# A change to a kernel

A Trainium2 kernel in Tile for eight cores. Each change is traced through the code before it is run; then its result is given, and at the end why.

## The inputs

From the reference program:

~~~python
kernel_name = 'mk_seq_preln_d1_jaxref_r4_c894bc'
~~~

The reference program's inputs, by name, type and shape, before any split over the cores:

~~~text
L0_attn_x: bfloat16 [4, 2048, 256]
L0_attn_wq: bfloat16 [256, 256]
L0_attn_bq: bfloat16 [256]
L0_attn_wk: bfloat16 [256, 256]
L0_attn_bk: bfloat16 [256]
L0_attn_wv: bfloat16 [256, 256]
L0_attn_bv: bfloat16 [256]
L0_attn_wo: bfloat16 [256, 256]
L0_attn_bo: bfloat16 [256]
L0_ffn_Wg: bfloat16 [8, 256, 256]
L0_ffn_Wu: bfloat16 [8, 256, 256]
L0_ffn_Wd: bfloat16 [8, 256, 256]
L0_ffn_Wr: bfloat16 [256, 8]
L0_ffn_temperature: bfloat16 [1]
~~~

## The kernel

This version passes the check below. Parts that the changes do not touch are left out, as marked.

~~~python
from concourse import bass, mybir
F32 = mybir.dt.float32
BF16 = mybir.dt.bfloat16
I32 = mybir.dt.int32
ALU = mybir.AluOpType
ACTF = mybir.ActivationFunctionType
ENG = mybir.EngineType
GOLDEN_CENTER = 0.36787944117144233
GOLDEN_LOWER = 0.5 - 0.28768207245178085
GOLDEN_UPPER = 0.5
def input_shard_spec():
    return {"L0_attn_x": (("core_a", "core_b"), None, None)}
MANUAL = {ENG.PE, ENG.DVE, ENG.Activation, ENG.Pool}
class Kern:
    CHUNKS = ((0, 256), (256, 256), (512, 256), (768, 128), (896, 128))
    WARM = 10
    KEEP = 600
    SPILL = 5
    LAG = 2
    def __init__(self, tc, ins, outs):
# ... lines 21 to 27 stand in the diff
        x = ins["L0_attn_x"]
        g = nc.gpsimd
        self.pid = nc.partition_id()
        self.par = self.pid % 2
        def load(name, shape, src, eng=None):
            t = cp.tile(shape, BF16, name=name)
            (eng or nc.sync).dma_start(out=t[:], in_=src)
            return t
        w2 = lambda n: ins["L0_attn_" + n][:, :].rearrange("(k p) n -> p k n", p=128)
        row = lambda n: ins["L0_attn_" + n][:].rearrange("(o n) -> o n", o=1)
        xin = lambda c: x[0, 512 * c:512 * (c + 1), :].rearrange("(j p) d -> p j d", p=128)
        xs0 = cp.tile([128, 4, 256], BF16, name="x0")
        for h, e in ((0, nc.sync), (1, nc.scalar)):
            e.dma_start(out=xs0[:, 2 * h:2 * h + 2, :], in_=xin(0)[:, 2 * h:2 * h + 2, :])
        self.x_sb = [xs0]
        self.wraw, self.brow = {}, {}
        self.wraw["wk"] = load("wk", [128, 2, 256], w2("wk"), nc.scalar)
        self.wraw["wq"] = load("wq", [128, 2, 256], w2("wq"), nc.sync)
        self.brow["bk"] = load("bk", [1, 256], row("bk"))
        self.brow["bq"] = load("bq", [1, 256], row("bq"))
        self.wraw["wv"] = load("wv", [128, 2, 256], w2("wv"), nc.sync)
        self.bvb = load("bvb", [128, 256], ins["L0_attn_bv"][:].partition_broadcast(128))
        for c in (1, 2, 3):
            self.x_sb.append(load(f"x{c}", [128, 4, 256], xin(c)))
        self.bob = load("bob", [128, 256], ins["L0_attn_bo"][:].partition_broadcast(128))
        self.tb = load("tb", [128, 1], ins["L0_ffn_temperature"][:].partition_broadcast(128))
        self.xo = cp.tile([128, 8, 256], BF16, name="xo")
        for i in range(8):
            nc.sync.dma_start(out=self.xo[:, i, :], in_=x[0, bass.ds(self.par + 256 * i, 128, step=2), :])
        self.wo = load("wo", [128, 2, 256], w2("wo"))
        self.wr = load("wr", [128, 2, 8], ins["L0_ffn_Wr"][:, :].rearrange("(k p) n -> p k n", p=128))
        self.wg = cp.tile([128, 8, 2, 256], BF16, name="wg")
        self.wu = cp.tile([128, 8, 2, 256], BF16, name="wu")
        self.wd = cp.tile([128, 8, 2, 256], BF16, name="wd")
        for e2 in range(4):
            for t, n in ((self.wg, "Wg"), (self.wu, "Wu"), (self.wd, "Wd")):
                nc.sync.dma_start(out=t[:, 2 * e2:2 * e2 + 2, :, :],
                                  in_=ins["L0_ffn_" + n][2 * e2:2 * e2 + 2, :, :].rearrange("e (k p) n -> p e k n", p=128))
        self.ident = cp.tile([128, 128], BF16, name="ident")
        g.memset(self.ident[:], 1.0)
        g.affine_select(out=self.ident[:], in_=self.ident[:], compare_op=ALU.is_equal, fill=0.0,
                        base=0, pattern=[[-1, 128]], channel_multiplier=1)
        self.mhalf = cp.tile([128, 4], F32, name="mhalf")
        g.memset(self.mhalf[:], -0.5)
        one = cp.tile([1, 1], BF16, name="one")
        nc.vector.memset(one[:], 1.0)
        act = cp.tile([1, 1], F32, name="act")
        nc.scalar.activation(out=act[:], in_=one[:], func=ACTF.Exp)
        self.wpad, self.bias = {}, {}
        brow = {}
        for n in ("wk", "wq"):
            w = cp.tile([128, 2, 16, 32], BF16, name=n + "p")
            (nc.vector if n == "wk" else g).memset(w[:].bitcast(I32), 0)
            self.wpad[n] = w
        for n in ("bk", "bq"):
            b = cp.tile([1, 16, 32], BF16, name=n + "p")
            g.memset(b[:].bitcast(I32), 0)
            brow[n] = b
        for n in ("wk", "wq"):
            nc.scalar.copy(self.wpad[n][:, :, :, 0:16], self.wraw[n][:].rearrange("p k (h i) -> p k h i", i=16))
        pt = self.ps.tile([128, 512], F32, name="pbias", tag="gu")
        for m, n in enumerate(("bk", "bq")):
            nc.scalar.copy(brow[n][:, :, 0:16], self.brow[n][:].rearrange("p (h i) -> p h i", i=16))
            bf = brow[n][:].rearrange("p h i -> p (h i)")
            for q in range(4):
                nc.tensor.matmul(pt[:, 4 * m + q:4 * m + q + 1], bf[:, 128 * q:128 * (q + 1)], one[:], start=True, stop=True)
            for k in range(2):
                nc.tensor.matmul(pt[:, 8 + 2 * m + k:9 + 2 * m + k], self.brow[n][:, 128 * k:128 * (k + 1)], one[:], start=True, stop=True)
        bs = cp.tile([128, 12], F32, name="bs")
        nc.scalar.copy(bs[:], pt[:, 0:12])
        self.bias = {"bk": bs[:, 0:4], "bq": bs[:, 4:8], "uk": bs[:, 8:10], "uq": bs[:, 10:12]}
    def init_v(self, c):
        g = self.nc.gpsimd
        g.memset(self.V[c][:].bitcast(I32), 0)
        g.memset(self.V[c][:, :, :, 16:17], 1.0)
    def init_kq(self, c):
        for q in range(4):
            self.nc.gpsimd.memset(self.QT[q][c][:].bitcast(I32), 0)
            self.nc.gpsimd.memset(self.KT[q][c][:].bitcast(I32), 0)
    def setup_mask(self):
        nc, cp = self.nc, self.const
# ... lines 109 to 115 left out
        g.tensor_copy(parf[:], two[:, bass.ds(nc.gpsimd.partition_id() % 2, 1)])
        itf = cp.tile([128, 64], F32, name="itf")
        g.tensor_copy(itf[:], it[:])
        self.mask = cp.tile([128, 2, 2, 64], BF16, name="mask")
        for a in range(2):
            for b in range(2):
                g.tensor_scalar(out=self.mask[:, a, b, :], in0=itf[:], scalar1=parf[:, 0:1], scalar2=0.0, op0=ALU.add, op1=ALU.is_ge)
    def bias_xo(self, i):
        self.nc.gpsimd.tensor_add(self.xo[:, i, :], self.xo[:, i, :], self.bob[:])
    def setup3(self):
        nc, cp = self.nc, self.const
        tf = cp.tile([128, 1], F32, name="tf")
        tb = self.tb
        nc.vector.tensor_copy(tf[:], tb[:])
        self.tinv = cp.tile([128, 1], F32, name="tinv")
        nc.vector.reciprocal(self.tinv[:], tf[:])
        nc.vector.tensor_scalar(out=self.tinv[:], in0=self.tinv[:], scalar1=0.5, scalar2=None, op0=ALU.mult)
    def ln_stats(self, src, n, name):
        nc, wp = self.nc, self.small
        st = wp.tile([128, n, 6], F32, name=name + "st")
        mv = wp.tile([128, n, 2], F32, name=name + "mv")
        for j in range(n):
            nc.vector.bn_stats(out=st[:, j, :], in_=src(j))
        for j in range(n):
            nc.vector.bn_aggr(out=mv[:, j, :], in_=st[:, j, :])
        v = wp.tile([128, n], F32, name=name + "v")
        nc.gpsimd.tensor_scalar(out=v[:], in0=mv[:, :, 1], scalar1=1.0, scalar2=1e-5, op0=ALU.mult, op1=ALU.add)
        r = wp.tile([128, n], F32, name=name + "r")
        nc.gpsimd.tensor_tensor(out=r[:], in0=v[:], in1=self.mhalf[:, 0:n], op=ALU.pow)
        return mv, r
    def mm(self, out, lhsT, rhs, start, stop, **kw):
        m = lhsT.shape[-1]
        for r in range(0, m, 32):
            self.nc.tensor.matmul(out[r:r + 32], lhsT[:, r:r + 32], rhs, start=start, stop=stop, **kw)
        self.cols += rhs.free_size()
    def tr(self, out, in_):
        for r in range(0, in_.shape[-1], 32):
            self.nc.tensor.transpose(out[r:r + 32], in_[:, r:r + 32], self.ident[:])
        self.cols += 128
    def ln_apply(self, src, dst, mv, r, n):
        for j in range(n):
            self.nc.vector.tensor_scalar(out=dst[:, j, :], in0=src(j), scalar1=mv[:, j, 0:1], scalar2=r[:, j:j + 1],
                                         op0=ALU.subtract, op1=ALU.mult)
    def proj0(self):
        nc = self.nc
        z = self.zero = self.const.tile([128, 512], BF16, name="zero")
        nc.vector.memset(z[:].bitcast(I32), 0)
        w = self.psd.tile([128, 2, 256], F32, name="pd")
        for _ in range(self.WARM):
            self.mm(w[:].rearrange("p a b -> p (a b)"), self.ident[:], z[:], True, True)
        x = self.x_sb[0]
        xn = self.work.tile([128, 4, 256], BF16, name="xn")
        st = [self.ln_stats(lambda j: x[:, 2 * h + j, :], 2, "l1") for h in range(2)]
        pts = [self.ps.tile([128, 2, 256], BF16, name="ptr", tag="gu") for h in range(2)]
        for h in range(2):
            mv, r = st[h]
            self.ln_apply(lambda j: x[:, 2 * h + j, :], xn[:, 2 * h:2 * h + 2], mv, r, 2)
            for t in range(2):
                for k in range(2):
                    self.tr(pts[h][:, k, 128 * t:128 * (t + 1)], xn[:, 2 * h + t, 128 * k:128 * (k + 1)])
        nc.scalar.copy(self.xnT[0][:, :, 0:256], pts[0][:])
        nc.vector.tensor_copy(self.xnT[0][:, :, 256:512], pts[1][:])
        wk = self.wpad["wk"][:].rearrange("p k h i -> p k (h i)")
        wq = self.wpad["wq"][:].rearrange("p k h i -> p k (h i)")
        def kq_k(g, eng):
            pk = self.ps.tile([128, 512], F32, name="pk", tag="gu")
            for k in range(2):
                self.mm(pk, wk[:, k, 128 * g:128 * (g + 1)], self.xnT[0][:, k, :], k == 0, k == 1)
            if eng is nc.scalar:
                nc.scalar.activation(out=self.KT[g][0][:], in_=pk[:], func=ACTF.Identity, bias=self.bias["bk"][:, g:g + 1], scale=1.0)
            else:
                nc.vector.tensor_scalar(out=self.KT[g][0][:], in0=pk[:], scalar1=self.bias["bk"][:, g:g + 1], scalar2=None, op0=ALU.add)
        def kq_q(g):
            pq = self.ps.tile([128, 256], F32, name="pq", tag="gu")
            for k in range(2):
                nc.tensor.matmul(pq[:], wq[:, k, 128 * g:128 * (g + 1)], self.xnT[0][:, k, bass.ds(self.par, 256, step=2)], start=(k == 0), stop=(k == 1))
            nc.vector.tensor_scalar(out=self.QT[g][0][:], in0=pq[:], scalar1=self.bias["bq"][:, g:g + 1], scalar2=None, op0=ALU.add)
        kq_k(0, nc.scalar)
        kq_q(0)
        V = self.v_pieces(0)
        return [lambda: kq_k(1, nc.vector), lambda: kq_q(1), V[0], V[1],
                lambda: kq_k(2, nc.vector), lambda: kq_q(2), lambda: kq_k(3, nc.vector), lambda: kq_q(3)]
    def v_pieces(self, c):
        nc = self.nc
        def p_v(h):
            def f():
                pv = self.ps.tile([128, 2, 256], F32, name="pv", tag="gu")
                for jj in range(2):
                    j = 2 * h + jj
                    for k in range(2):
                        self.mm(pv[:, jj, :], self.xnT[c][:, k, 128 * j:128 * (j + 1)], self.wraw["wv"][:, k, :], k == 0, k == 1)
                nc.vector.tensor_tensor(out=self.V[c][:, 2 * h:2 * h + 2, :, 0:16], in0=pv[:].rearrange("p j (h i) -> p j h i", i=16),
# ... lines 208 to 227 stand in the diff
                    self.tr(pt[:, k, 128 * j:128 * (j + 1)], xn[:, j, 128 * k:128 * (k + 1)])
            nc.vector.tensor_copy(self.xnT[c][:], pt[:])
        def spread(dst, src, h):
            for g in range(2):
                for r in range(4):
                    nc.sync.dma_start(out=dst[2 * h + g][c][32 * r:32 * r + 16, :], in_=src[64 * g + 16 * r:64 * g + 16 * r + 16, :])
        def p_k(h):
            def f():
                pk = self.ps.tile([128, 512], F32, name="pk", tag="gu")
                for k in range(2):
                    self.mm(pk, self.wraw["wk"][:, k, 128 * h:128 * (h + 1)], self.xnT[c][:, k, :], k == 0, k == 1)
                ku = self.work.tile([128, 512], BF16, name="ku")
                nc.vector.tensor_scalar(out=ku[:], in0=pk[:], scalar1=self.bias["uk"][:, h:h + 1], scalar2=None, op0=ALU.add)
                spread(self.KT, ku, h)
            return f
        def p_q(h):
            def f():
                pq = self.ps.tile([128, 256], F32, name="pq", tag="gu")
                for k in range(2):
                    nc.tensor.matmul(pq[:], self.wraw["wq"][:, k, 128 * h:128 * (h + 1)], self.xnT[c][:, k, bass.ds(self.par, 256, step=2)], start=(k == 0), stop=(k == 1))
                qu = self.work.tile([128, 256], BF16, name="qu")
# ... lines 249 to 255 stand in the diff
            res = [([(d, 0, 256), (d + 1, 64, 0), (d + 3, 192, 192)], 512, ((0, 1), (192, 2))), ([(d + 2, 128, 0)], 128, ((0, 1),))]
        else:
            extra = [(j, 0, 192 + n * i) for i, j in enumerate(range(d - d % 4, d))]
            res = [([(d, 0, 64), (d + 1, 64, 0)] + extra, 192 + n * len(extra), ((0, 2),))]
            d -= d % 4
        m = 512 // n
        for j in range(0, d, m):
            res.append(([(j + i, 0, n * i) for i in range(m)], 512, ()))
        return res
    def later(self, n, f):
        self.due.append([n, f])
    def run_due(self):
        for d in self.due:
            d[0] -= 1
        now = [f for n, f in self.due if n <= 0]
        self.due = [d for d in self.due if d[0] > 0]
        for f in now:
            f()
    def attn(self):
        nc = self.nc
        seq = []
        for c, (q0, nq) in enumerate(self.CHUNKS):
            for g in range(4):
                ps = self.pairs(q0, nq)
                done = 0
                tot = sum(len(p[0]) for p in ps)
                for n, (blks, w, masks) in enumerate(ps):
                    seq.append(dict(c=c, g=g, blks=blks, w=w, masks=masks, first=done, tot=tot, last=(n == len(ps) - 1), start=(n == 0), P={}))
                    done += len(blks)
        N = len(seq)
        left = {c: sum(1 for s in seq if s["c"] == c) for c in range(len(self.CHUNKS))}
# ... lines 287 to 299 stand in the diff
                    O = self.pso.tile([128, 512], F32, name="O")
                self.av(a, O)
                if a["last"]:
                    nq = self.CHUNKS[a["c"]][1]
                    ob = self.osb.tile([128, 256], BF16, name="Osb")
                    nc.vector.tensor_copy(ob[:, 0:nq], O[:, 0:nq])
# ... lines 306 to 333 stand in the diff
        q0, nq = self.CHUNKS[s["c"]]
        qt, qs = q0 // 256, q0 % 256
        S = self.pss.tile([128, 2, 512], F32, name="S")
        P = self.pp.tile([128, 2, 512], BF16, name="P")
        for (j, qo, col) in s["blks"]:
            for b in range(2):
# ... lines 340 to 350 stand in the diff
        nq = self.CHUNKS[s["c"]][1]
        for i, (j, qo, col) in enumerate(s["blks"]):
            for r in range(4):
                nc.tensor.matmul(O[32 * r:32 * r + 32, qo:nq], self.V[j // 4][:, j % 4, 4 * g + r, :], s["P"][r // 2][:, r % 2, col:col + nq - qo],
                                 start=(s["first"] + i == 0), stop=(s["first"] + i == s["tot"] - 1))
    def post(self, c, Osb):
        nc = self.nc
        q0, nq = self.CHUNKS[c]
        T = nq // 128
        st = {}
        def p1():
            for t in range(T):
                self.bias_xo(q0 // 128 + t)
            pt = self.ps.tile([128, 2, 16, 32], BF16, name="pot", tag="gu")
            for t in range(T):
                for g in range(4):
                    self.tr(pt[:, t, 4 * g:4 * g + 4, :].rearrange("p h i -> p (h i)"), Osb[g][:, 128 * t:128 * (t + 1)])
            rc = self.small.tile([128, 2, 16, 1], F32, name="rc")
            nc.vector.reciprocal(rc[:, 0:T], pt[:, 0:T, :, 16:17])
            on = self.work.tile([128, 2, 16, 16], BF16, name="on")
            for t in range(T):
                nc.vector.tensor_tensor(out=on[:, t], in0=pt[:, t, :, 0:16], in1=rc[:, t].to_broadcast([128, 16, 16]), op=ALU.mult)
            st["on"] = on
            self.later(1, p2)
        def p2():
            pt = self.ps.tile([128, 2, 256], BF16, name="pat", tag="gu")
            on = st["on"][:].rearrange("p t h i -> p t (h i)")
            for k in range(2):
                for t in range(T):
                    self.tr(pt[:, k, 128 * t:128 * (t + 1)], on[:, t, 128 * k:128 * (k + 1)])
            at = self.work.tile([128, 2, 256], BF16, name="at")
            nc.vector.tensor_copy(at[:, :, 0:nq], pt[:, :, 0:nq])
            st["at"] = at
            self.later(1, p3)
        def p3():
            px = self.ps.tile([128, 2, 256], F32, name="px", tag="gu")
            at = st["at"]
            for t in range(T):
                for k in range(2):
                    self.mm(px[:, t, :], at[:, k, 128 * t:128 * (t + 1)], self.wo[:, k, :], k == 0, k == 1)
            x1 = self.x1p.tile([128, 2, 256], F32, name="x1")
            i0 = q0 // 128
# ... lines 393 to 402 stand in the diff
                for t in range(T):
                    self.tr(pt[:, k, 128 * t:128 * (t + 1)], st["xn"][:, t, 128 * k:128 * (k + 1)])
            xt = self.x1p.tile([128, 2, 256], BF16, name="xt2")
            nc.vector.tensor_copy(xt[:, :, 0:nq], pt[:, :, 0:nq])
            st["xt"] = xt
            self.later(1, p5)
        def p5():
            pl = self.ps.tile([128, 2, 8], F32, name="pl", tag="gu")
# ... lines 411 to 419 stand in the diff
            wt = self.work.tile([16, 128], BF16, name="wt")
            nc.vector.tensor_copy(wt[0:8 * T], pw[0:8 * T])
            dr = self.dram.tile([16, 128], BF16, name=f"wdr{c}")
            nc.sync.dma_start(out=dr[0:8 * T], in_=wt[0:8 * T])
# ... lines 424 to 481 stand in the diff
                for i in range(2):
# ... lines 483 to 521 stand in the diff
                    y = self.work.tile([128, 2, 256], BF16, name="y")
# ... lines 523 to 550 stand in the diff
            cc.wait_inc(sem, inc, acquire=[rv[:]])
        o = self.out[:, 2 * q0:2 * (q0 + nq), :].rearrange("b (t p two) d -> two p b t d", two=2, p=128)
        for par in range(2):
            for b in range(4):
                nc.sync.dma_start(out=o[par, :, b], in_=rv[:, 2 * b + par, :].rearrange("p (t d) -> p t d", t=T))
    def run(self):
        tc = self.tc
        with (
            tc.sbuf_pool(name="const", bufs=1) as self.const,
            tc.sbuf_pool(name="work", bufs=2) as self.work,
# ... lines 561 to 567 stand in the diff
            tc.psum_pool(name="ps", bufs=2) as self.ps,
            tc.psum_pool(name="psd", bufs=1) as self.psd,
            tc.psum_pool(name="pso", bufs=1) as self.pso,
            tc.psum_pool(name="pss", bufs=2) as self.pss,
        ):
            with tc.manual_schedule(engines=MANUAL):
                cp = self.const
                self.xnT = [cp.tile([128, 2, 512], BF16, name=f"xnT{c}") for c in range(4)]
                self.KT = [[cp.tile([128, 512], BF16, name=f"KT{g}_{c}") for c in range(4)] for g in range(4)]
                self.QT = [[cp.tile([128, 256], BF16, name=f"QT{g}_{c}") for c in range(4)] for g in range(4)]
                self.V = [cp.tile([128, 4, 16, 32], BF16, name=f"V{c}") for c in range(4)]
# ... lines 579 to 589 stand in the diff
~~~

## The check

Each version is built for the chip and then run in the instruction-level simulator with its race detector on. The run must end, and the outputs must be finite and agree with the reference within bounds. A version can fail by a data race, a semaphore race, a deadlock, NaN or inf, wrong values, a read of memory that it has not written, or a refusal by the build. The simulator fills memory that was never written with NaN and refuses most reads of bytes that still belong to an earlier tile. Tile gives a tile its slot at its first write; tiles of one tag take their slots in the order in which the code first writes them, while other ready work may be reordered; a deadlock over slots is found when the kernel is built.

## Change 1, to the kernel above

~~~diff
--- before.py
+++ after.py
@@ -21,7 +21,8 @@
         self.tc, self.nc = tc, tc.nc
         self.ins, self.out = ins, outs[0]
         self.qa, self.qb, self.due = [], [], []
-        self.cols = 0
+        self.cols, self.gu = 0, 0
+        self.late, self.tiny, self.qd, self.scalers, self.downs = [], [], [], [], 0
     def setup(self):
         nc, tc, ins = self.nc, self.tc, self.ins
         cp = self.const
@@ -208,20 +209,19 @@
                                         in1=self.bvb[:].rearrange("p (o h i) -> p o h i", o=1, i=16).to_broadcast([128, 2, 16, 16]), op=ALU.add)
             return f
         return [p_v(0), p_v(1)]
-    def proj_pieces(self, c):
-        nc = self.nc
+    def ln_pieces(self, c):
+        x = self.x_sb[c]
         st = {}
-        x = self.x_sb[c]
         def p_st():
-            self.init_v(c)
-            self.init_kq(c)
             st["mv"], st["r"] = self.ln_stats(lambda j: x[:, j, :], 4, "l1")
         def p_ln():
-            xn = self.work.tile([128, 4, 256], BF16, name="xn")
-            self.ln_apply(lambda j: x[:, j, :], xn, st["mv"], st["r"], 4)
-            st["xn"] = xn
+            self.xn[c] = self.work.tile([128, 4, 256], BF16, name="xn")
+            self.ln_apply(lambda j: x[:, j, :], self.xn[c], st["mv"], st["r"], 4)
+        return p_st, p_ln
+    def proj_pieces(self, c):
+        nc = self.nc
         def p_tr():
-            xn = st["xn"]
+            xn = self.xn[c]
             pt = self.ps.tile([128, 2, 512], BF16, name="ptr", tag="gu")
             for j in range(4):
                 for k in range(2):
@@ -249,7 +249,7 @@
                 nc.vector.tensor_scalar(out=qu[:], in0=pq[:], scalar1=self.bias["uq"][:, h:h + 1], scalar2=None, op0=ALU.add)
                 spread(self.QT, qu, h)
             return f
-        return [p_st, p_ln, p_tr, p_k(0), p_q(0), p_k(1), p_q(1)] + self.v_pieces(c)
+        return [p_tr, p_k(0), p_q(0), p_k(1), p_q(1)] + self.v_pieces(c)
     def pairs(self, q0, n):
         d = q0 // 64
         if n == 256:
@@ -287,13 +287,28 @@
         O = None
         self.Osb = {}
         credit = 0.0
-        self.qk(seq[0], 0)
+        c0 = -1
+        self.qk(seq[0], 0)()
         for n in range(N + self.LAG):
             if n < N:
-                self.qk(seq[n], 1)
-            if n + 1 < N:
-                self.qk(seq[n + 1], 0)
-            self.cols = 0
+                self.qk(seq[n], 1)()
+            self.pop_tiny(2)
+            ex = self.qk(seq[n + 1], 0) if n + 1 < N else None
+            self.cols = self.gu = 0
+            if n < N:
+                c = seq[n]["c"]
+                rem = left[c]
+                if c != c0:
+                    c0 = c
+                    self.start_chunk(c)
+                todo = len(self.qa) + self.downs
+                credit = min(2.0, credit + todo / (rem + (self.SPILL if n + rem < N else 0))) if todo else 0.0
+                if self.qa:
+                    if credit >= 1 and self.qa[0][0]:
+                        self.qa.pop(0)[1]()
+                        credit -= 1
+            if ex:
+                ex()
             if n >= self.LAG:
                 a = seq[n - self.LAG]
                 if a["start"]:
@@ -306,28 +321,62 @@
                     self.Osb[a["g"]] = ob
                     if a["g"] == 3:
                         self.post(a["c"], dict(self.Osb))
+            self.pop_tiny(2)
             if n < N:
-                c = seq[n]["c"]
-                rem = left[c]
                 self.run_due()
                 for _ in range(-(-len(self.qb) // rem)):
                     self.qb.pop(0)()
-                if self.qa:
-                    credit += len(self.qa) / (rem + (self.SPILL if n + rem < N else 0))
-                    while credit >= 1 and self.qa:
-                        self.qa.pop(0)()
-                        credit -= 1
+                    self.pop_tiny(1)
+                while credit >= 1:
+                    if self.qa and not self.qa[0][0]:
+                        self.qa.pop(0)[1]()
+                    elif self.qd:
+                        self.qd.pop(0)()
+                        self.downs -= 1
+                    else:
+                        break
+                    credit -= 1
+                self.run_scale()
                 left[c] -= 1
-                if left[c] == 0 and self.proj:
-                    self.qb += self.proj.pop(0)
                 if n >= self.LAG and not a["last"]:
                     while self.cols < self.KEEP:
                         self.mm(O[:, 256:512], self.ident[:], self.zero[:, 0:256], False, False, skip_group_check=True)
-        self.tail = True
-        while self.due or self.qb or self.qa:
+            self.flush_late()
+        self.tail, self.fin = True, None
+        while not self.fin or self.downs:
             self.run_due()
             if self.qa:
-                self.qa.pop(0)()
+                self.qa.pop(0)[1]()
+            if self.qd:
+                self.qd.pop(0)()
+                self.downs -= 1
+            self.run_scale()
+            self.flush_late()
+            if not self.fin:
+                self.pop_tiny(99)
+        self.fin()
+        while self.due:
+            self.run_due()
+    def run_scale(self):
+        if self.scalers and self.scalers[0]():
+            self.scalers.pop(0)
+    def pop_tiny(self, k):
+        for _ in range(k):
+            if self.tiny:
+                self.tiny.pop(0)()
+    def flush_late(self):
+        while self.late:
+            self.late.pop(0)()
+            self.pop_tiny(1)
+    def start_chunk(self, c):
+        if c < 3:
+            self.qb += self.proj_pieces(c + 1)
+        if c < 2:
+            self.init_v(c + 2)
+            self.init_kq(c + 2)
+            a, b = self.ln_pieces(c + 2)
+            self.later(3, a)
+            self.later(5, b)
     def qk(self, s, u):
         nc = self.nc
         g, w = s["g"], s["w"]
@@ -340,11 +389,13 @@
                 r = 2 * u + b
                 nc.tensor.matmul(S[:, b, col:col + nq - qo], self.KT[g][j // 4][32 * r:32 * r + 32, 128 * (j % 4):128 * (j % 4 + 1)],
                                  self.QT[g][qt][32 * r:32 * r + 32, qs + qo:qs + nq], start=True, stop=True)
-        nc.scalar.activation(out=P[:, :, 0:w], in_=S[:, :, 0:w], func=ACTF.Exp, scale=0.25)
-        for col, m in s["masks"]:
-            v = P[:, :, col:col + 64 * m]
-            nc.gpsimd.tensor_mul(v, v, self.mask[:, :, 0:m, :].rearrange("p a b t -> p a (b t)"))
         s["P"][u] = P
+        def ex():
+            nc.scalar.activation(out=P[:, :, 0:w], in_=S[:, :, 0:w], func=ACTF.Exp, scale=0.25)
+            for col, m in s["masks"]:
+                v = P[:, :, col:col + 64 * m]
+                nc.gpsimd.tensor_mul(v, v, self.mask[:, :, 0:m, :].rearrange("p a b t -> p a (b t)"))
+        return ex
     def av(self, s, O):
         nc = self.nc
         g = s["g"]
@@ -393,10 +444,13 @@
             nc.vector.tensor_tensor(out=x1[:, 0:T], in0=px[:, 0:T], in1=self.xo[:, i0:i0 + T, :], op=ALU.add)
             st["x1"] = x1
             st["mv"], st["r"] = self.ln_stats(lambda t: x1[:, t, :], T, "l2")
+            self.later(1, p3b)
+        def p3b():
+            x1 = st["x1"]
             xn = self.work.tile([128, 2, 256], BF16, name="xn2")
             self.ln_apply(lambda t: x1[:, t, :], xn, st["mv"], st["r"], T)
             st["xn"] = xn
-            self.later(2, p4)
+            self.later(1, p4)
         def p4():
             pt = self.ps.tile([128, 2, 256], BF16, name="pxt", tag="gu")
             for k in range(2):
@@ -411,9 +465,12 @@
             for t in range(T):
                 for k in range(2):
                     self.mm(pl[:, t, :], st["xt"][:, k, 128 * t:128 * (t + 1)], self.wr[:, k, :], k == 0, k == 1)
-            st["W"] = self.route(pl, T)
-            self.ffn_pieces(c, st)
-            self.later(3, p6)
+            if c == len(self.CHUNKS) - 1:
+                self.route(pl, T, st, None)
+                self.fin = lambda: self.last_ffn(c, st)
+            else:
+                self.route(pl, T, st, lambda: self.later(1, p6))
+                self.ffn_pieces(c, st)
         def p6():
             pw = self.ps.tile([16, 128], BF16, name="pw", tag="gu")
             nc.tensor.transpose(pw[0:8 * T], st["W"][:, :, 0:T].rearrange("p e t -> p (e t)"), self.ident[:])
@@ -424,58 +481,54 @@
             wb = self.wbp.tile([128, 8, 256], BF16, name="wb")
             nc.sync.dma_start(out=wb[:, :, 0:nq], in_=dr[0:8 * T].rearrange("a q -> (a q)").partition_broadcast(128).rearrange("p (e q) -> p e q", e=8))
             st["wb"] = wb
+            self.later(2, lambda: st.update(ready=True))
         self.later(1, p1)
-    def route(self, pl, N):
+    def route(self, pl, N, st, done):
         nc, sp = self.nc, self.small
         v = nc.vector
         T = lambda n, k=8: sp.tile([128, N, k], F32, name=f"{n}{N}")
-        th, inh, z, ds, w, fb = (T(n) for n in ("th", "inh", "zone", "dist", "rw", "fb"))
+        th, z, d, ds, w, fb, m8, rp, fw, u = (T(n) for n in ("th", "zone", "d", "dist", "rw", "fb", "m8", "rep", "fw", "u"))
+        ws, no, rs = (T(n, 1) for n in ("ws", "no", "rs"))
+        last = done is None
+        W = st["W"] = sp.tile([128, 8, N], F32 if last else BF16, name=f"W{N}{last}")
         nc.scalar.activation(out=th[:], in_=pl[:, 0:N, :], func=ACTF.Tanh, scale=self.tinv[:, 0:1])
-        v.tensor_scalar(out=inh[:], in0=th[:], scalar1=0.5, scalar2=0.5, op0=ALU.mult, op1=ALU.add)
-        v.tensor_scalar(out=z[:], in0=inh[:], scalar1=GOLDEN_LOWER, scalar2=None, op0=ALU.is_ge)
-        v.scalar_tensor_tensor(out=z[:], in0=inh[:], scalar=GOLDEN_UPPER, in1=z[:], op0=ALU.is_le, op1=ALU.mult)
-        v.tensor_scalar(out=inh[:], in0=inh[:], scalar1=-GOLDEN_CENTER, scalar2=None, op0=ALU.add)
-        v.scalar_tensor_tensor(out=ds[:], in0=inh[:], scalar=-1.0, in1=inh[:], op0=ALU.mult, op1=ALU.max)
-        W = sp.tile([128, 8, N], BF16, name=f"W{N}")
-        def rest():
+        q = self.tiny.append
+        def exps():
             nc.scalar.activation(out=w[:], in_=ds[:], func=ACTF.Exp, scale=-10.0)
             nc.scalar.activation(out=fb[:], in_=ds[:], func=ACTF.Exp, scale=-1.0 / 0.3)
-            v.tensor_mul(w[:], w[:], z[:])
-            ws, no = T("ws", 1), T("no", 1)
-            v.tensor_reduce(out=ws[:], in_=w[:], axis=mybir.AxisListType.X, op=ALU.add)
-            v.tensor_scalar(out=no[:], in0=ws[:], scalar1=1e-8, scalar2=None, op0=ALU.is_lt)
-            m8, rep = T("m8"), T("rep")
+        def start():
+            q(lambda: v.tensor_scalar(out=d[:], in0=th[:], scalar1=0.5, scalar2=0.5 - GOLDEN_CENTER, op0=ALU.mult, op1=ALU.add))
+            q(lambda: v.scalar_tensor_tensor(out=ds[:], in0=d[:], scalar=-1.0, in1=d[:], op0=ALU.mult, op1=ALU.max))
+            q(lambda: v.tensor_scalar(out=z[:], in0=th[:], scalar1=2 * GOLDEN_LOWER - 1, scalar2=None, op0=ALU.is_ge))
+            q(lambda: v.scalar_tensor_tensor(out=z[:], in0=th[:], scalar=2 * GOLDEN_UPPER - 1, in1=z[:], op0=ALU.is_le, op1=ALU.mult))
+            self.later(1, lambda: (exps(), self.later(1, rest)))
+        def rest():
+            q(lambda: v.tensor_mul(w[:], w[:], z[:]))
             for t in range(N):
-                v.max(out=m8[:, t, :], in_=fb[:, t, :])
-            v.memset(m8[:, :, 2:8], 2.0)
+                q(lambda t=t: v.max(out=m8[:, t, :], in_=fb[:, t, :]))
+            q(lambda: v.tensor_reduce(out=ws[:], in_=w[:], axis=mybir.AxisListType.X, op=ALU.add))
+            q(lambda: v.memset(m8[:, :, 2:8], 2.0))
+            q(lambda: v.tensor_scalar(out=no[:], in0=ws[:], scalar1=1e-8, scalar2=None, op0=ALU.is_lt))
             for t in range(N):
-                v.match_replace(out=rep[:, t, :], in_to_replace=m8[:, t, :], in_values=fb[:, t, :], imm_value=0.0)
-            fw = T("fw")
-            v.tensor_sub(fw[:], fb[:], rep[:])
-            fs = T("fs", 1)
-            v.tensor_reduce(out=fs[:], in_=fw[:], axis=mybir.AxisListType.X, op=ALU.add)
-            v.tensor_scalar(out=fs[:], in0=fs[:], scalar1=1e-8, scalar2=None, op0=ALU.max)
-            v.reciprocal(fs[:], fs[:])
-            v.tensor_mul(fs[:], fs[:], no[:])
-            v.tensor_mul(fw[:], fw[:], fs[:].to_broadcast([128, N, 8]))
-            keep = T("keep", 1)
-            v.tensor_scalar(out=keep[:], in0=no[:], scalar1=-1.0, scalar2=1.0, op0=ALU.mult, op1=ALU.add)
-            v.tensor_mul(w[:], w[:], keep[:].to_broadcast([128, N, 8]))
-            v.tensor_add(w[:], w[:], fw[:])
-            v.tensor_reduce(out=ws[:], in_=w[:], axis=mybir.AxisListType.X, op=ALU.add)
-            v.tensor_scalar(out=ws[:], in0=ws[:], scalar1=1e-8, scalar2=None, op0=ALU.max)
-            v.reciprocal(ws[:], ws[:])
-            v.tensor_scalar(out=ws[:], in0=ws[:], scalar1=0.5, scalar2=None, op0=ALU.mult)
-            v.tensor_mul(W[:].rearrange("p e t -> p t e"), w[:], ws[:].to_broadcast([128, N, 8]))
-        self.later(1, rest)
-        return W
+                q(lambda t=t: v.match_replace(out=rp[:, t, :], in_to_replace=m8[:, t, :], in_values=fb[:, t, :], imm_value=0.0))
+            q(lambda: v.tensor_sub(fw[:], fb[:], rp[:]))
+            for t in range(N):
+                q(lambda t=t: v.scalar_tensor_tensor(out=u[:, t, :], in0=fw[:, t, :], scalar=no[:, t, :], in1=w[:, t, :], op0=ALU.mult, op1=ALU.add))
+            q(lambda: v.tensor_reduce(out=rs[:], in_=u[:], axis=mybir.AxisListType.X, op=ALU.add))
+            q(lambda: v.tensor_scalar(out=rs[:], in0=rs[:], scalar1=1e-8, scalar2=None, op0=ALU.max))
+            q(lambda: v.reciprocal(rs[:], rs[:]))
+            for t in range(N):
+                q(lambda t=t: v.tensor_scalar(out=W[:, :, t], in0=u[:, t, :], scalar1=rs[:, t, :], scalar2=0.5, op0=ALU.mult, op1=ALU.mult))
+            if done:
+                q(done)
+        self.later(1, start)
     def ffn_pieces(self, c, st):
         nc = self.nc
         q0, nq = self.CHUNKS[c]
         T = nq // 128
         ne = 256 // nq
         U = 8 // ne
-        H, A = {}, {}
+        H, A, HW = {}, {}, {}
         D = {}
         def mm(ps, w, u):
             for e in range(ne):
@@ -483,39 +536,48 @@
                     for k in range(2):
                         self.mm(ps[:, e, i, :], w[:, ne * u + e, k, 128 * i:128 * (i + 1)], st["xt"][:, k, 0:nq], k == 0, k == 1)
         shape = [128, ne, 2, nq]
+        def ps(name):
+            if self.tail:
+                t = self.pss.tile([128, 2, 512], F32, name="S")
+                return t[:, 0, :].rearrange("p (e i q) -> p e i q", e=ne, i=2)
+            return self.ps.tile(shape, F32, name=name, tag="gu")[:]
         def gate(u):
             def f():
-                pg = self.ps.tile(shape, F32, name="pg", tag="gu")
+                pg = ps("pg")
                 mm(pg, self.wg, u)
                 t = self.work.tile(shape, BF16, name="tanh", tag="tanh")
-                nc.scalar.activation(out=t[:], in_=pg[:], func=ACTF.Tanh, scale=0.5)
-                a = self.work.tile(shape, BF16, name="sil", tag="sil")
-                nc.vector.scalar_tensor_tensor(out=a[:], in0=t[:], scalar=1.0, in1=pg[:], op0=ALU.add, op1=ALU.mult)
-                A[u] = a
+                nc.scalar.activation(out=t[:], in_=pg, func=ACTF.Tanh, scale=0.5)
+                def fin():
+                    a = self.work.tile(shape, BF16, name="sil", tag="sil")
+                    nc.vector.scalar_tensor_tensor(out=a[:], in0=t[:], scalar=1.0, in1=pg, op0=ALU.add, op1=ALU.mult)
+                    A[u] = a
+                self.late.append(fin)
             return f
         def up(u):
             def f():
-                pu = self.ps.tile(shape, F32, name="pu", tag="gu")
+                pu = ps("pu")
                 mm(pu, self.wu, u)
-                h = self.hp.tile(shape, BF16, name="h", tag="h")
-                nc.vector.tensor_tensor(out=h[:], in0=pu[:], in1=A.pop(u)[:], op=ALU.mult)
-                H[u] = h
+                def fin():
+                    h = self.hp.tile(shape, BF16, name="h", tag="h")
+                    nc.vector.tensor_tensor(out=h[:], in0=pu, in1=A.pop(u)[:], op=ALU.mult)
+                    H[u] = h
+                self.late.append(fin)
             return f
         def scale(u):
             hw = self.hp.tile(shape, BF16, name="hw", tag="hw")
             w = st["wb"][:, ne * u:ne * (u + 1), 0:nq].rearrange("p e (o q) -> p e o q", o=1).to_broadcast(shape)
             nc.gpsimd.tensor_tensor(out=hw[:], in0=H[u][:], in1=w, op=ALU.mult)
-            H[u] = hw
+            HW[u] = hw
         def down(u):
             def f():
                 if u == 0:
                     D["d"] = self.psd.tile([128, 2, 256], F32, name="pd")
                 d = D["d"]
-                n, N = 0, ne * T * 2
+                n = 0
                 for e in range(ne):
                     for t in range(T):
                         for i in range(2):
-                            self.mm(d[:, t, :], H[u][:, e, i, 128 * t:128 * (t + 1)], self.wd[:, ne * u + e, i, :],
+                            self.mm(d[:, t, :], HW[u][:, e, i, 128 * t:128 * (t + 1)], self.wd[:, ne * u + e, i, :],
                                     u == 0 and n == 0, u == U - 1 and e == ne - 1 and i == 1, skip_group_check=True)
                             n += 1
                 if u == U - 1:
@@ -523,28 +585,66 @@
                     nc.vector.tensor_tensor(out=y[:, 0:T], in0=d[:, 0:T], in1=st["x1"][:, 0:T], op=ALU.add)
                     self.later(1, lambda: self.send(c, y))
             return f
-        def scaled(f, u):
-            def g():
-                if u >= 0:
-                    scale(u)
-                f()
-            return g
-        LAG = 3
-        for u in range(U + LAG):
-            if u < U:
-                self.qa.append(gate(u))
-                self.qa.append(scaled(up(u), u - LAG + 1))
-            else:
-                uu = u - LAG + 1
-                if uu < U:
-                    self.qa.append(lambda uu=uu: scale(uu))
-            if u >= LAG:
-                self.qa.append(down(u - LAG))
+        def next_scale():
+            u = D.setdefault("u", 0)
+            if u < U and st.get("ready") and u in H:
+                scale(u)
+                D["u"] += 1
+                self.qd.append(down(u))
+            return D["u"] == U
+        for u in range(U):
+            self.qa.append((True, gate(u)))
+            self.qa.append((False, up(u)))
+        self.scalers.append(next_scale)
+        self.downs += U
+    def last_ffn(self, c, st):
+        nc = self.nc
+        q0, nq = self.CHUNKS[c]
+        assert nq == 128
+        shape = [128, 2, 2, 128]
+        d = [self.pss.tile([128, 2, 512], F32, name="S") for _ in range(2)]
+        H = {}
+        def gu(u):
+            p = []
+            for w in (self.wg, self.wu):
+                t = self.ps.tile(shape, F32, name="pg", tag="gu")
+                for e in range(2):
+                    for i in range(2):
+                        for k in range(2):
+                            self.mm(t[:, e, i, :], w[:, 2 * u + e, k, 128 * i:128 * (i + 1)], st["xt"][:, k, 0:128], k == 0, k == 1)
+                p.append(t)
+            t = self.work.tile(shape, BF16, name="tanh", tag="tanh")
+            nc.scalar.activation(out=t[:], in_=p[0][:], func=ACTF.Tanh, scale=0.5)
+            a = self.work.tile(shape, BF16, name="sil", tag="sil")
+            nc.vector.scalar_tensor_tensor(out=a[:], in0=t[:], scalar=1.0, in1=p[0][:], op0=ALU.add, op1=ALU.mult)
+            h = H[u] = self.hp.tile(shape, BF16, name="h", tag="h")
+            nc.vector.tensor_tensor(out=h[:], in0=p[1][:], in1=a[:], op=ALU.mult)
+        def dn(u):
+            for e in range(2):
+                for i in range(2):
+                    self.mm(d[u // 2][:, u % 2, 256 * e:256 * (e + 1)], H[u][:, e, i, :], self.wd[:, 2 * u + e, i, :], i == 0, i == 1)
+        for u in range(5):
+            if u < 4:
+                gu(u)
+                self.pop_tiny(6)
+            if u:
+                dn(u - 1)
+            while self.due and u < 3:
+                self.run_due()
+        self.pop_tiny(99)
+        acc = st["x1"][:, 0, :]
+        y = self.work.tile([128, 2, 256], BF16, name="y")
+        wf = st["W"]
+        for e in range(8):
+            src = d[e // 4][:, (e // 2) % 2, 256 * (e % 2):256 * (e % 2) + 256]
+            out = y[:, 0, :] if e == 7 else acc
+            nc.vector.scalar_tensor_tensor(out=out, in0=src, scalar=wf[:, e, 0:1], in1=acc, op0=ALU.mult, op1=ALU.add)
+        self.send(c, y)
     def send(self, c, y):
         nc, tc = self.nc, self.tc
         q0, nq = self.CHUNKS[c]
         T = nq // 128
-        rv = self.const.tile([128, 8, 256 * T], BF16, name=f"rv{c}")
+        rv = self.rvp.tile([128, 8, 256 * T], BF16, name=f"rv{T}")
         with tc.collective(replica_groups=[list(range(8))], shared_outs=[rv[:]], sems=1) as cc:
             (sem,) = cc.sems
             inc = cc.remote_dma_broadcast_einops(rv[:], y[:, 0:T].rearrange("p t d -> p (t d)"), remote_sem=sem, repeat="R p f -> S p R f")
@@ -561,7 +661,8 @@
             tc.sbuf_pool(name="small", bufs=2) as self.small,
             tc.sbuf_pool(name="x1p", bufs=3) as self.x1p,
             tc.sbuf_pool(name="wbp", bufs=2) as self.wbp,
-            tc.sbuf_pool(name="hp", bufs=6) as self.hp,
+            tc.sbuf_pool(name="rvp", bufs=2) as self.rvp,
+            tc.sbuf_pool(name="hp", bufs=9) as self.hp,
             tc.sbuf_pool(name="osb", bufs=8) as self.osb,
             tc.sbuf_pool(name="pp", bufs=8) as self.pp,
             tc.tile_pool(name="dram", bufs=1, space=bass.MemoryType.DRAM) as self.dram,
@@ -579,11 +680,16 @@
                 self.tail = False
                 self.setup()
                 p0 = self.proj0()
+                self.xn = {}
                 self.init_v(0)
                 self.setup_mask()
+                st, ln = self.ln_pieces(1)
+                st()
+                self.later(2, ln)
+                self.init_v(1)
+                self.init_kq(1)
                 self.setup3()
-                self.qb += p0 + self.proj_pieces(1)
-                self.proj = [self.proj_pieces(2), self.proj_pieces(3)]
+                self.qb += p0
                 self.attn()
 def kernel(tc, ins, outs):
     Kern(tc, ins, outs).run()
~~~

### Trace

1. The diff in order.
- `__init__`: adds `late`, `tiny`, `qd`, `scalers`, `downs`.
- `ln_pieces` is split out of `proj_pieces`; `self.xn[c]` is the tile handed over.
- `attn`: `qk` returns its Exp and masks as `ex`; gates are issued before `ex`, ups and downs after `run_due`; DVE finishers go in `late`, router operations in `tiny`. The tail loop has a new condition and new steps, and `self.fin()` is new.
- `post`: new `p3b`; `p5` sets `self.fin` for the last chunk; `ready` is set two turns after `p6`.
- `route`: queued closures over tags `th1`, `d1`, `dist1`, and so on.
- `ffn_pieces`: finishers, `HW`, `next_scale`; the tail takes its PSUM from `S`. `last_ffn` is new and uses two `S` tiles.
- `send`: `rv{T}` from `rvp`, two slots. `hp` grows from 6 to 9.

2. Does `xn[1]` exist before `p_tr`? `run` calls `self.later(2, ln)`, so it is written in the second `run_due`, n=1. At n=0 `qb` holds 8 pieces plus 7, and rem=8 gives two per trip. `p_tr` is the ninth piece, n=4. For chunk 2, `self.later(5, b)` at n=0 runs at n=4, and its `p_tr` is queued at n=8. The two `xn` slots suffice. Closed.

3. Can a late finisher deadlock the `gu` slots? `pg` stays held until `flush_late`, after `run_due` and the `qb` pieces. Those pieces each take the other slot and release it with their own copy, issued at once. `pu` comes after them, and `if self.qa and not self.qa[0][0]` admits only one up before a gate is at the head. So at most `pg` and `pu` are held together with no other `gu` tile behind them, and both finishers follow. Slots come from the free ones, so no cycle shows.

4. Are H and HW named before use? `gate.fin` writes `A[u]` before `up.fin` pops it, in list order. `scale` demands `u in H`; `down(u)` is queued after `HW[u]`. Closed. On `x1`, the last chunk accumulates in place with DVE operations on PSUM `src` and SBUF `acc`: one PSUM tensor each, which the Trainium skill permits for VectorE.

5. Does the router's queue keep its order in the main loop? `start` appends four closures: d, ds, z, z. `exps`, which reads `ds`, is `later(1)`. Between consecutive `run_due` calls the loop has `self.pop_tiny(2)` twice, four pops, so the write of `ds` is issued before `exps`. For chunk 3 (N=1): AV ends at n=65, p1 65, p2 66, p3 67, p3b 68, p4 69, p5 70, start 71, exps 72. Good in the main loop.

6. Sequence lengths for the tail: `pairs` gives 2, 4, 6, 4, 4 items, times four heads groups: 8, 16, 24, 16, 16, so N=80. The last AV is at n=81, `post(4)` there; `run_due` needs n<N and is not called. Tail turns: T1 p1, T2 p2, T3 p3, T4 p3b, T5 p4, T6 p5. At T6 `self.fin` is set and `self.later(1, start)` is the new due item.

7. How many downs remain then? Chunk 3 has U=4. Its `rest` runs at n=73 and queues 13 closures, `done` last. With four pops a trip and those of `flush_late`, `done` falls about n=75 or 76, `p6` about 76, `ready` about 78. `run_scale` then scales u=0 at 78, u=1 at 79. Down 0 can go at 79, leaving three. T1 to T3 take the others, one each, while `run_scale` supplies u=2 and u=3. Chunk 2's leftover, about six units at n=70, shares up to two credits a trip over nine trips with eight gates and ups, and is used up. Downs reach zero around T3 or T4, before T6. A trip or two of error does not bring it to T7.

8. So the condition `while not self.fin or self.downs` ends after T6, with `due` holding `start` and `tiny` without any of the last chunk's four closures. `self.fin()` enters `last_ffn`. At u=0: `gu(0)`, then `self.pop_tiny(6)` finds nothing of this route. `dn` is skipped. Then
`while self.due and u < 3: self.run_due()`
First call: `start` appends d, ds, z, z and registers the exps lambda. `due` is not empty, so the second call follows with no `pop_tiny` between: `exps()` issues `nc.scalar.activation(out=w[:], in_=ds[:], ...)`. Third call: `rest` appends its closures. Only at u=1 does `pop_tiny(6)` issue the write of `d`, then of `ds`.

9. Is `ds` perhaps written elsewhere? `ds` is a fresh `dist1` tile made in this `route` call; its only writer is the queued closure. Chunk 3's tile of the same tag is another tile. So the Exp reads a tile with no write before it, in program order, on a manually ordered engine. A dependency tracker sees a read with no producer and cannot order it after a later write.

10. Does another exit turn avoid it? If downs end earlier, the exit is still T6. If they last past T7, `start` runs at T7, `pop_tiny(99)` is skipped because `fin` is set, and `flush_late` pops at most one for the single `qa` item, so `ds` is still unwritten when T8 runs `exps`. Only downs ending exactly at T7 would let `pop_tiny(6)` come between. Step 7 gives no such count.

11. Other new places: two `rv2` slots serve three chunks and the third reuse waits for the output stores; lines around the collective's wait are partly left out. `last_ffn` starts each column region of `d` with its own start flag and finishes it before the next, so a later bit clear in the bank costs no partial sum, as the Trainium skill describes for PSUM.

12. Weighing: the certain item is the Exp of the last chunk's `ds` ahead of its writer, set by the Python issue order and not by timing. The slot and collective places show no fault. The forecast is a read of never-written memory in the final router; NaN is a second form of the same fault.

Verdict before the run: it reads memory that it has not written, or goes out of bounds (chance of passing: 10 in 100).

### Result

The version read memory that it had not written, or went out of bounds.

~~~text
concourse.bass_interp.WorkerFailure: Worker process crashed during simulation: 1 (exit code 1), 2 (exit code 1), 3 (exit code 1), 4 (exit code 1), 5 (exit code 1), 6 (exit code 1), 7 (exit code 1), 8 (exit code 1)
Worker 1 raised RuntimeError: Attempt to read data for sbuf tensor dist1_5946 (id: 534) accessed memory that's uninitialized
(The other workers' errors are in this exception's `raised`, and on stderr.)
~~~

## Trying a fix

Step 8 found it, and step 10 its twin in the tail loop. Worker 1's `dist1_5946` (id 534) is the final route's `ds` (`name=f"{n}{N}"`, N=1). The repair tried here pops the queued writers between the turns of `start` and `exps`, in `last_ffn` and in the tail.

~~~diff
--- before.py
+++ after.py
@@ -353,6 +353,5 @@
             self.run_scale()
             self.flush_late()
-            if not self.fin:
-                self.pop_tiny(99)
+            self.pop_tiny(99)
         self.fin()
         while self.due:
@@ -632,4 +631,5 @@
             while self.due and u < 3:
                 self.run_due()
+                self.pop_tiny(6)
         self.pop_tiny(99)
         acc = st["x1"][:, 0, :]
~~~

`start` queues four closures and six are popped before `exps`, so `ds` and `z` are written first; the twelve closures of `rest` follow both Exps. The tail now pops on every turn. No tile is added, and only the place of small vector operations moves. The remaining risk is a second fault behind the first, in the unfinished part of the run: the reused `rv2` slots, the two `S` tiles of `last_ffn`, or the values. None shows in the code. Chance of passing: 83 in 100.

The patched version passed the check.

The run confirms that the Exps of the final route now follow the writers of `ds`, with correct outputs in the simulator; the patched version was not run on a chip. The message names only a `dist1` tile, and chunk 3's route makes one too; that route's Exps are issued in the main loop, at n=72 by step 5, which the patch does not touch, so the tile is the final route's. Six is the limit of the new pop: only the four closures of `start` are there to be popped before `exps`. With the traced exit after T6 the pop in `last_ffn` is the one that cures the fault, and no closure of this route waits for the unconditional pop in the tail; with an exit after T8 or later it would be the tail's pop. Neither was tested alone. Gates, finishers and queued router operations all stay.

## Why change 1 failed

The rule comes from the check's own terms, a read of memory that it has not written: here the bytes of `ds` must have a write issued before the Exps read them. Before the change, `route` issued the vector operations that write `ds` directly and only then called `self.later(1, rest)`, so Python order put every write ahead of both Exps.

A chip would be harmed: by the code, the Exps take whatever bytes the slot holds before `ds` is written, and the routing weights are computed from their results.

The trace in hindsight. Step 8 decided it and step 9 closed it: turns advance `due` while only pops issue the writers.

Step 6's "8, 16, 24, 16, 16" holds on a recount. `pairs` appends a further item per `m` earlier blocks (m = 2 for n=256, 4 for n=128): for q0=768, d is 12, giving 1+3 = 4 items, and for q0=896 d is cut from 14 to 12, likewise 4; q0=0, 256, 512 give 2, 4, 6. The sum of 80 is therefore right.

Step 7's counts of downs are estimates, resting on credits; step 10 rests on them to exclude an exit exactly at T7, the one turn that would let `pop_tiny(6)` issue the writers first. The failing run agrees with any exit turn but T7, and does not measure which. The patched version pops between turns in both loops, so it does not depend on that count.

False: step 11, "lines around the collective's wait are partly left out". The listing and the diff together print all of `send`, the `cc.wait_inc` line included. Step 11's "third reuse" is also miscounted: three chunks on two `rv2` slots make one reuse, at the third use. The patched version leaves `rv2` and the collective unchanged.

To carry over. When writers move into a queue drained by one counter and their reader into another advanced by turns, check in every loop that advances the reader's list, the tail included, that enough is popped from the writers' queue in between to issue all the writers that the reader needs.
